# A change to a kernel

A Trainium2 kernel in Tile for eight cores. Each change is traced through the code before it is run; then its result is given, and at the end why.

## The inputs

From the reference program:

~~~python
kernel_name = 'mk_xattn_seq_d2_seqx_r2_c9be3d'
~~~

The reference program's inputs, by name, type and shape, before any split over the cores:

~~~text
x: bfloat16 [8, 100, 512]
ctx_1024: bfloat16 [8, 722, 512]
L0_xattn_wq: bfloat16 [512, 512]
L0_xattn_bq: bfloat16 [512]
L0_xattn_wk: bfloat16 [512, 512]
L0_xattn_bk: bfloat16 [512]
L0_xattn_wv: bfloat16 [512, 512]
L0_xattn_bv: bfloat16 [512]
L0_xattn_wo: bfloat16 [512, 512]
L0_xattn_bo: bfloat16 [512]
L0_xattn_ln1_g: bfloat16 [512]
L0_xattn_ln1_b: bfloat16 [512]
L0_xattn_ln2_g: bfloat16 [512]
L0_xattn_ln2_b: bfloat16 [512]
L0_xattn_w1: bfloat16 [512, 2048]
L0_xattn_b1: bfloat16 [2048]
L0_xattn_w2: bfloat16 [2048, 512]
L0_xattn_b2: bfloat16 [512]
L1_xattn_Wq: bfloat16 [512, 1024]
L1_xattn_Wk: bfloat16 [512, 1024]
L1_xattn_Wv: bfloat16 [512, 1024]
L1_xattn_Wfc: bfloat16 [1024, 512]
L1_xattn_gamma: bfloat16 [512]
L1_xattn_beta: bfloat16 [512]
~~~

## The kernel

This version passes the check below.

~~~python
from concourse import mybir
BF = mybir.dt.bfloat16
F32 = mybir.dt.float32
ACT = mybir.ActivationFunctionType
OP = mybir.AluOpType
AX = mybir.AxisListType
ENG = mybir.EngineType
SQ, SK, E = 100, 722, 512
SKP = 768
KT = 6
KN = [128] * 5 + [82]
TABLE = "natural_log_exp_and_others"
def input_shard_spec():
    b = ("core_a", "core_b", "hbm")
    return {"x": (b, None, None), "ctx_1024": (b, None, None)}
def kernel(tc, ins, outs):
    nc = tc.nc
    from contextlib import ExitStack
    with ExitStack() as es:
        cst = es.enter_context(tc.sbuf_pool(name="cst", bufs=1))
        wk_ = es.enter_context(tc.sbuf_pool(name="work", bufs=3))
        ps1 = es.enter_context(tc.psum_pool(name="ps1", bufs=2))
        psS = es.enter_context(tc.psum_pool(name="psS", bufs=4))
        es.enter_context(tc.manual_schedule(engines={ENG.PE, ENG.Activation, ENG.DVE}))
        def T(shape, dt, name):
            return cst.tile(shape, dt, name=name)
        def P1T():
            return ps1.tile([128, 2, 512], F32, name="p1")
        def S(shape=(128, 512), dt=F32):
            return psS.tile(list(shape), dt, name="s")
        craw = T([128, KT, E], BF, "craw")
        xs = T([128, E], BF, "xs")
        ctx = ins["ctx_1024"]
        for t in range(2):
            nc.sync.dma_start(out=craw[:, t, :], in_=ctx[0, t * 128 : t * 128 + 128, :])
        def wtile(key, kt, n):
            return T([128, kt, n], BF, "w_" + key), ins[key][:, :].rearrange("(k p) n -> p k n", p=128)
        wk, wk_d = wtile("L0_xattn_wk", 4, 512)
        wq, wq_d = wtile("L0_xattn_wq", 4, 512)
        wv, wv_d = wtile("L0_xattn_wv", 4, 512)
        wo, wo_d = wtile("L0_xattn_wo", 4, 512)
        w1, w1_d = wtile("L0_xattn_w1", 4, 2048)
        w2, w2_d = wtile("L0_xattn_w2", 16, 512)
        Wk = [T([128, 4, 512], BF, f"Wk{i}") for i in range(2)]
        Wk_d = ins["L1_xattn_Wk"][:, :].rearrange("(k p) n -> p k n", p=128)
        Wq, Wq_d = wtile("L1_xattn_Wq", 4, 1024)
        Wv, Wv_d = wtile("L1_xattn_Wv", 4, 1024)
        Wf, Wf_d = wtile("L1_xattn_Wfc", 8, 512)
        nc.sync.dma_start(out=Wv[:, :, 0:512], in_=Wv_d[:, :, 0:512])
        nc.sync.dma_start(out=craw[:, 2:5, :], in_=ctx[0, 256:640, :].rearrange("(t p) d -> p t d", p=128))
        nc.sync.dma_start(out=craw[:82, 5, :], in_=ctx[0, 640:722, :])
        nc.sync.dma_start(out=xs[:SQ, :], in_=ins["x"][0, :, :])
        nc.sync.dma_start(out=Wk[0][:], in_=Wk_d[:, :, 0:512])
        nc.sync.dma_start(out=wk[:], in_=wk_d)
        nc.sync.dma_start(out=wq[:], in_=wq_d)
        nc.sync.dma_start(out=wv[:], in_=wv_d)
        nc.sync.dma_start(out=Wk[1][:], in_=Wk_d[:, :, 512:1024])
        nc.sync.dma_start(out=Wv[:, :, 512:1024], in_=Wv_d[:, :, 512:1024])
        nc.sync.dma_start(out=wo[:], in_=wo_d)
        nc.sync.dma_start(out=w1[:], in_=w1_d)
        nc.sync.dma_start(out=w2[:], in_=w2_d)
        nc.sync.dma_start(out=Wq[:], in_=Wq_d)
        nc.sync.dma_start(out=Wf[:], in_=Wf_d)
        prmA = T([16, 128], BF, "prmA")
        prmB = T([24, 128], BF, "prmB")
        for i, nme in enumerate(["ln1_g", "ln1_b", "bk", "bq"]):
            nc.scalar.dma_start(out=prmA[4 * i : 4 * i + 4, :], in_=ins["L0_xattn_" + nme][:].rearrange("(a b) -> a b", b=128))
        nc.scalar.preload_act_table_set(TABLE)
        ident = T([128, 128], BF, "ident")
        nc.gpsimd.memset(ident[:], 0.0)
        nc.gpsimd.affine_select(
            out=ident[:], in_=ident[:], compare_op=OP.not_equal, fill=1.0, base=0, pattern=[[-1, 128]], channel_multiplier=1
        )
        ones = T([1, 128], BF, "ones")
        nc.gpsimd.memset(ones[:], 1.0)
        eps_t = {}
        for e in (1e-5, 1e-6):
            t = T([128, 1], F32, "eps%d" % len(eps_t))
            nc.gpsimd.memset(t[:], e)
            eps_t[e] = t
        mv = T([128, KT + 1, 2], F32, "mv")
        nc.gpsimd.memset(mv[:], 1.0)
        def bload(key):
            t = T([128, E], BF, "b_" + key)
            nc.gpsimd.dma_start(out=t[:], in_=ins[key][:].partition_broadcast(128))
            return t
        bvB = bload("L0_xattn_bv")
        for i, (nme, r0, nr) in enumerate([("ln2_g", 0, 4), ("ln2_b", 4, 4), ("b1", 8, 16)]):
            nc.gpsimd.dma_start(out=prmB[r0 : r0 + nr, :], in_=ins["L0_xattn_" + nme][:].rearrange("(a b) -> a b", b=128))
        K0T = T([128, 4, SKP], BF, "K0T")
        Q0T = T([128, 4, SQ], BF, "Q0T")
        V0 = T([128, KT, 16, 33], BF, "V0")
        K1T = T([128, 8, SKP], BF, "K1T")
        V1 = T([128, KT, 16, 65], BF, "V1")
        Q1T = T([128, 8, SQ], BF, "Q1T")
        nc.gpsimd.memset(K0T[:, :, SK:SKP], 0.0)
        nc.gpsimd.memset(K1T[:, :, SK:SKP], 0.0)
        nc.gpsimd.memset(V0[:, :, :, 32:33], 1.0)
        nc.gpsimd.memset(V1[:, :, :, 64:65], 1.0)
        sel0 = T([128, 128], BF, "sel0")
        nc.gpsimd.memset(sel0[:], 0.0)
        sel1 = T([128, 128], BF, "sel1")
        nc.gpsimd.memset(sel1[:], 0.0)
        for r in range(4):
            nc.gpsimd.memset(sel0[32 * r : 32 * r + 1, :], 1.0)
        for r in range(2):
            nc.gpsimd.memset(sel1[64 * r : 64 * r + 1, :], 1.0)
        NM = 4
        ms = []
        for i in range(NM):
            m = T([128, 128], BF, f"m{i}")
            nc.gpsimd.memset(m[:], 0.0)
            ms.append(m)
        NP = 3
        pTs = []
        for i in range(NP):
            p = T([128, 2, KT, 128], BF, f"pT{i}")
            nc.gpsimd.memset(p[:, :, :, SQ:128], 0.0)
            pTs.append(p)
        rows = T([1, 2, E], BF, "rows")
        nc.gpsimd.dma_start(out=rows[:, 0, :], in_=ins["L0_xattn_bo"][:].unsqueeze(0))
        b2B = bload("L0_xattn_b2")
        gaB = bload("L1_xattn_gamma")
        beB = bload("L1_xattn_beta")
        def rstd_of(out, var, eps):
            nc.scalar.activation(out, var, ACT.Ln, bias=eps_t[eps][: var.shape[0], :])
            nc.scalar.activation(out, out, ACT.Exp, scale=-0.5)
        st = T([128, KT + 1, 6], F32, "st")
        rs = T([128, KT + 1, 1], F32, "rs")
        cn = T([128, KT, E], BF, "cn")
        xn = T([128, E], BF, "xn")
        cT = T([128, 4, SK], BF, "cT")
        nT = T([128, 4, SK], BF, "nT")
        def ln_stats(i, src, n):
            nc.vector.bn_stats(st[:n, i, :], src)
            nc.vector.bn_aggr(mv[:n, i, :], st[:n, i, :])
        def ln_apply(i, dst, src, n):
            nc.vector.tensor_scalar(dst, src, mv[:n, i, 0:1], rs[:n, i, :], OP.subtract, OP.mult)
        HK = [(0, 384), (384, 338)]
        def raw_tr(t):
            n = KN[t]
            ps = S((128, 4, 128), BF)
            for d in range(4):
                nc.tensor.transpose(ps[:, d, :n], craw[:n, t, d * 128 : (d + 1) * 128], ident[:n, :n])
            nc.scalar.copy(cT[:, :, t * 128 : t * 128 + n], ps[:, :, :n])
        def ln_tr(hf, d, eng):
            k0, kw = HK[hf]
            ps = S((128, 384), BF)
            for t in range(3 * hf, 3 * hf + 3):
                n = KN[t]
                nc.tensor.transpose(
                    ps[:, t * 128 - k0 : t * 128 - k0 + n], cn[:n, t, d * 128 : (d + 1) * 128], ident[:n, :n]
                )
            if eng == 0:
                nc.vector.tensor_scalar(nT[:, d, k0 : k0 + kw], ps[:, :kw], G1[:, d : d + 1], B1[:, d : d + 1], OP.mult, OP.add)
            else:
                nc.scalar.activation(
                    nT[:, d, k0 : k0 + kw], ps[:, :kw], ACT.Identity, bias=B1[:, d : d + 1], scale=G1[:, d : d + 1]
                )
        def transp4(dst, src, scale=None, bias=None):
            ps = S((128, 4, 128), BF)
            for d in range(4):
                nc.tensor.transpose(ps[:, d, :SQ], src[:SQ, d * 128 : (d + 1) * 128], ident[:SQ, :SQ])
            if scale is None:
                nc.vector.tensor_copy(dst[:], ps[:, :, :SQ])
            else:
                for d in range(4):
                    nc.vector.tensor_scalar(
                        dst[:, d, :], ps[:, d, :SQ], scale[:, d : d + 1], bias[:, d : d + 1], OP.mult, OP.add
                    )
        def kproj(ps, j, w, src, hf):
            for d in range(4):
                nc.tensor.matmul(
                    ps, w[:, d, j * 128 : (j + 1) * 128], src[:, d, hf * 361 : hf * 361 + 361], start=d == 0, stop=d == 3
                )
        def k1_full(j):
            ps = P1T()
            for hf in range(2):
                kproj(ps[:, hf, :361], j % 4, Wk[j // 4], cT, hf)
            nc.scalar.copy(K1T[:, j, 0:SK].rearrange("p (h k) -> p h k", h=2), ps[:, :, :361])
        def k1_half(j, hf):
            ps = S()
            kproj(ps[:, :361], j % 4, Wk[j // 4], cT, hf)
            nc.scalar.copy(K1T[:, j, hf * 361 : hf * 361 + 361], ps[:, :361])
        def k0_half(j, hf):
            ps = S()
            kproj(ps[:, :361], j, wk, nT, hf)
            nc.scalar.activation(K0T[:, j, hf * 361 : hf * 361 + 361], ps[:, :361], ACT.Identity, bias=BK[:, j : j + 1])
        def v1_half(t, hf):
            n = KN[t]
            ps = S()
            for d in range(4):
                nc.tensor.matmul(
                    ps[:n, :], cT[:, d, t * 128 : t * 128 + n], Wv[:, d, hf * 512 : hf * 512 + 512], start=d == 0, stop=d == 3
                )
            nc.scalar.copy(V1[:n, t, hf * 8 : hf * 8 + 8, 0:64], ps[:n, :].rearrange("p (h e) -> p h e", e=64))
        def v0_one(t, _):
            n = KN[t]
            ps = S()
            for d in range(4):
                nc.tensor.matmul(ps[:n, :], nT[:, d, t * 128 : t * 128 + n], wv[:, d, :], start=d == 0, stop=d == 3)
            nc.vector.tensor_tensor(
                V0[:n, t, :, 0:32],
                ps[:n, :].rearrange("p (h e) -> p h e", e=32),
                bvB[:n, :].rearrange("p (h e) -> p h e", e=32),
                OP.add,
            )
        def q_proj(dst, w, src, g, bias):
            ps = S((128, 4, 128), F32)
            for j in range(4):
                for d in range(4):
                    nc.tensor.matmul(
                        ps[:, j, :SQ], w[:, d, (g + j) * 128 : (g + j + 1) * 128], src[:, d, :], start=d == 0, stop=d == 3
                    )
            if bias is None:
                nc.vector.tensor_copy(dst[:, g : g + 4, :], ps[:, :, :SQ])
            else:
                nc.vector.tensor_tensor(
                    dst[:, g : g + 4, :], ps[:, :, :SQ], bias.unsqueeze(2).to_broadcast([128, 4, SQ]), OP.add
                )
        fill = []
        def filler(k=1):
            for _ in range(k):
                if fill:
                    f, a, b = fill.pop(0)
                    f(a, b)
        warm = T([128, 512], BF, "warm")
        nc.vector.memset(warm[:], 0.0)
        wps = S()
        for i in range(7):
            nc.tensor.matmul(wps[:], warm[:, 0:128], warm[:])
        for t in range(2):
            ln_stats(t, craw[:, t, :], 128)
            raw_tr(t)
        v1_half(0, 0)
        v1_half(1, 0)
        for t in range(2, 5):
            ln_stats(t, craw[:, t, :], 128)
            if t == 2:
                rstd_of(rs[:, 0:3, 0], mv[:, 0:3, 1], 1e-5)
            raw_tr(t)
        v1_half(2, 0)
        for t in range(3):
            ln_apply(t, cn[:, t, :], craw[:, t, :], 128)
        ln_stats(5, craw[:82, 5, :], 82)
        raw_tr(5)
        v1_half(3, 0)
        v1_half(4, 0)
        ln_stats(6, xs[:SQ, :], SQ)
        pA_ps = S((128, 16), BF)
        nc.tensor.transpose(pA_ps[:, :16], prmA[:16, :], ident[:16, :16])
        PA = T([128, 16], F32, "PA")
        nc.vector.tensor_copy(PA[:], pA_ps[:, :16])
        G1, B1, BK, BQ = [PA[:, 4 * i : 4 * i + 4] for i in range(4)]
        rstd_of(rs[:, 3:7, 0], mv[:, 3:7, 1], 1e-5)
        for t in range(3, 6):
            ln_apply(t, cn[: KN[t], t, :], craw[: KN[t], t, :], KN[t])
        ln_apply(6, xn[:SQ, :], xs[:SQ, :], SQ)
        v1_half(5, 0)
        for d in range(4):
            ln_tr(0, d, d % 2)
        k1_full(0)
        for d in range(4):
            ln_tr(1, d, d % 2)
        xnT = T([128, 4, SQ], BF, "xnT")
        transp4(xnT, xn, G1, B1)
        k1_full(1)
        k0_half(0, 0)
        k0_half(0, 1)
        q_proj(Q0T, wq, xnT, 0, BQ)
        k1_full(2)
        OT0 = T([128, 4, SQ], BF, "OT0")
        OT1 = T([128, 8, SQ], BF, "OT1")
        class Attn:
            def __init__(self, L):
                self.L = L
                self.QT, self.KT_, self.V, self.OT = (Q0T, K0T, V0, OT0) if L == 0 else (Q1T, K1T, V1, OT1)
                self.dh = 32 if L == 0 else 64
                self.R = 4 if L == 0 else 2
                self.sel = sel0 if L == 0 else sel1
                self.scale = 1.0 / 32**0.5 if L == 0 else 1.0 / 8.0
                self.copy = nc.scalar.copy if L else nc.vector.tensor_copy
                self.mT = {}
                self.oq = None
                self.ready = None
            def loc(self, p, k):
                h = 2 * p + k
                return h // self.R, (h % self.R) * self.dh
            def p1(self, p, k):
                j, a = self.loc(p, k)
                m = ms[p % NM]
                tl = P1T()
                for hf in range(2):
                    yield nc.tensor.matmul(
                        tl[:SQ, hf, :361],
                        self.QT[a : a + self.dh, j, :],
                        self.KT_[a : a + self.dh, j, hf * 361 : hf * 361 + 361],
                    )
                nc.vector.tensor_reduce(m[:SQ, a : a + 1], tl[:SQ, :, :361], AX.XY, OP.max, negate=True)
            def mt(self, p):
                m = ms[p % NM]
                ps = S((128, 128), BF)
                nc.tensor.transpose(ps[:, :SQ], m[:SQ, :], ident[:SQ, :SQ])
                mT = wk_.tile([128, SQ], BF, name="mT")
                self.copy(mT[:], ps[:, :SQ])
                self.mT[p] = mT
            def p2(self, p, k, h, s=None):
                j, a = self.loc(p, k)
                dh = self.dh
                if s is None:
                    s = S()
                for i in range(3):
                    kt = 3 * h + i
                    yield nc.tensor.matmul(
                        s[:, i * SQ : (i + 1) * SQ],
                        self.KT_[a : a + dh, j, kt * 128 : kt * 128 + 128],
                        self.QT[a : a + dh, j, :],
                        start=i == 0,
                        stop=False,
                    )
                yield nc.tensor.matmul(
                    s[:, : 3 * SQ],
                    self.sel[a : a + dh, :],
                    self.mT[p][a : a + dh, :].unsqueeze(1).to_broadcast([dh, 3, SQ]),
                    start=False,
                    stop=True,
                )
                nc.scalar.activation(
                    pTs[p % NP][:, k, 3 * h : 3 * h + 3, :SQ],
                    s[:, : 3 * SQ].rearrange("p (k q) -> p k q", q=SQ),
                    ACT.Exp,
                    scale=self.scale,
                )
            def av(self, p):
                dh = self.dh
                w = dh + 1
                o = S((128, 2, w))
                for k in range(2):
                    h = 2 * p + k
                    for kt in range(KT):
                        n = KN[kt]
                        nc.tensor.matmul(
                            o[:, k, :], pTs[p % NP][:n, k, kt, :], self.V[:n, kt, h, :], start=kt == 0, stop=kt == KT - 1
                        )
                pg = 1 if self.L else 2
                if p % pg == 0:
                    self.oq = wk_.tile([128, 2 * pg, dh], BF, name=f"oq{self.L}")
                c = 2 * (p % pg)
                ri = wk_.tile([128, 2], F32, name="ri")
                nc.vector.reciprocal(ri[:SQ, :], o[:SQ, :, dh])
                nc.vector.tensor_tensor(
                    self.oq[:SQ, c : c + 2, :], o[:SQ, :, 0:dh], ri[:SQ, :].unsqueeze(2).to_broadcast([SQ, 2, dh]), OP.mult
                )
                if p % pg == pg - 1:
                    self.ready = (p // pg, self.oq)
            def fin(self):
                if self.ready is None:
                    return
                j, oq = self.ready
                self.ready = None
                ps = S((128, 128), BF)
                nc.tensor.transpose(ps[:, :SQ], oq[:SQ].rearrange("p h e -> p (h e)"), ident[:SQ, :SQ])
                self.copy(self.OT[:, j, :], ps[:, :SQ])
        def inter(*gens):
            gens = [g for g in gens if g is not None]
            while gens:
                for g in list(gens):
                    try:
                        next(g)
                    except StopIteration:
                        gens.remove(g)
        fill += [(k0_half, 1, 0), (k0_half, 1, 1)] + [(v0_one, t, 0) for t in range(3)]
        fill += [(k0_half, 2, 0), (k0_half, 2, 1)] + [(v0_one, t, 0) for t in range(3, 6)]
        fill += [(k0_half, 3, 0), (k0_half, 3, 1)]
        fill += [(k1_half, j, hf) for j in range(3, 8) for hf in range(2)]
        fill += [(v1_half, t, 1) for t in range(KT)]
        A = Attn(0)
        lag = 3
        NF0 = [(1, 1), (1, 2), (1, 1), (1, 2), (1, 1), (1, 1), (1, 1), (1, 1), (1, 0), (1, 0), (1, 0), (0, 0)]
        for b in range(8 + lag + 1):
            has1, c, d = b < 8, b - lag, b - lag - 1
            has2 = 0 <= c < 8
            inter(
                A.p1(b, 0) if has1 else None,
                A.p2(c, 0, 0) if has2 else None,
                A.p2(c, 1, 0) if has2 else None,
            )
            if 0 <= b - 1 < 8:
                A.mt(b - 1)
            A.fin()
            filler(NF0[b][0])
            inter(
                A.p1(b, 1) if has1 else None,
                A.p2(c, 0, 1) if has2 else None,
                A.p2(c, 1, 1) if has2 else None,
            )
            if 0 <= d < 8:
                A.av(d)
            filler(NF0[b][1])
        psx = P1T()
        psx = psx[:, 0, :]
        nc.tensor.matmul(psx[:SQ, :], ident[:SQ, :SQ], xs[:SQ, :], start=True, stop=False)
        nc.tensor.matmul(psx[:SQ, :], ones[0:1, :SQ], rows[0:1, 0, :], start=False, stop=False)
        for j in range(3):
            nc.tensor.matmul(psx[:SQ, :], OT0[:, j, :], wo[:, j, :], start=False, stop=False)
        A.fin()
        filler(1)
        nc.tensor.matmul(psx[:SQ, :], OT0[:, 3, :], wo[:, 3, :], start=False, stop=True)
        PB = T([128, 24], F32, "PB")
        st2 = T([128, 6], F32, "st2")
        mv2 = T([128, 2], F32, "mv2")
        rs2 = T([128, 1], F32, "rs2")
        yn = T([128, E], BF, "yn")
        nc.vector.bn_stats(st2[:SQ, :], psx[:SQ, :])
        nc.vector.bn_aggr(mv2[:SQ, :], st2[:SQ, :])
        rstd_of(rs2[:SQ, :], mv2[:SQ, 1:2], 1e-5)
        pB_ps = S((128, 24), BF)
        nc.tensor.transpose(pB_ps[:, :24], prmB[:24, :], ident[:24, :24])
        nc.vector.tensor_copy(PB[:], pB_ps[:, :24])
        filler(3)
        G2, B2, BH = PB[:, 0:4], PB[:, 4:8], PB[:, 8:24]
        nc.vector.tensor_scalar(yn[:SQ, :], psx[:SQ, :], mv2[:SQ, 0:1], rs2[:SQ, :], OP.subtract, OP.mult)
        ynT = T([128, 4, SQ], BF, "ynT")
        nc.scalar.preload_act_table(ACT.Gelu)
        transp4(ynT, yn, G2, B2)
        x1b = T([128, E], F32, "x1b")
        nc.vector.tensor_tensor(x1b[:SQ, :], psx[:SQ, :], b2B[:SQ, :], OP.add)
        hT = T([128, 16, SQ], BF, "hT")
        for g in range(4):
            ps = S((128, 4, 128))
            for j in range(4):
                i = 4 * g + j
                for d in range(4):
                    nc.tensor.matmul(
                        ps[:, j, :SQ], w1[:, d, i * 128 : (i + 1) * 128], ynT[:, d, :], start=d == 0, stop=d == 3
                    )
            for j in range(4):
                i = 4 * g + j
                nc.scalar.activation(hT[:, i, :], ps[:, j, :SQ], ACT.Gelu, bias=BH[:, i : i + 1])
        ps = S()
        for i in range(16):
            nc.tensor.matmul(ps[:SQ, :], hT[:, i, :], w2[:, i, :], start=i == 0, stop=i == 15)
        nc.scalar.preload_act_table_set(TABLE)
        x2 = T([128, E], F32, "x2")
        x2h = T([128, E], BF, "x2h")
        x2l = T([128, E], BF, "x2l")
        nc.vector.tensor_tensor(x2h[:SQ, :], ps[:SQ, :], x1b[:SQ, :], OP.add)
        x2T = T([128, 4, SQ], BF, "x2T")
        filler(2)
        transp4(x2T, x2h)
        nc.vector.tensor_tensor(x2[:SQ, :], ps[:SQ, :], x1b[:SQ, :], OP.add)
        nc.gpsimd.tensor_tensor(x2l[:SQ, :], x2[:SQ, :], x2h[:SQ, :], OP.subtract)
        q_proj(Q1T, Wq, x2T, 0, None)
        q_proj(Q1T, Wq, x2T, 4, None)
        A = Attn(1)
        lag = 2
        NF1 = [(1, 1), (1, 1), (1, 0)]
        while len(fill) > 5:
            filler(1)
        for b in range(8):
            c, d = b - lag, b - lag - 1
            has2 = c >= 0
            inter(A.p1(b, 0), A.p2(c, 1, 0) if has2 else None)
            if b < 3:
                filler(NF1[b][0])
            if b >= 1:
                A.mt(b - 1)
            A.fin()
            if d >= 0:
                A.av(d)
            inter(A.p1(b, 1), A.p2(c, 0, 0) if has2 else None)
            if has2:
                inter(A.p2(c, 0, 1), A.p2(c, 1, 1))
            if b < 3:
                filler(NF1[b][1])
        psz = P1T()
        psz = psz[:, 0, :]
        def fc(j):
            nc.tensor.matmul(psz[:SQ, :], OT1[:, j, :], Wf[:, j, :], start=False, stop=j == 7)
        inter(A.p2(6, 0, 0), A.p2(6, 1, 0))
        A.mt(7)
        A.fin()
        A.av(5)
        nc.tensor.matmul(psz[:SQ, :], ident[:SQ, :SQ], x2h[:SQ, :], start=True, stop=False)
        inter(A.p2(6, 0, 1), A.p2(6, 1, 1))
        nc.tensor.matmul(psz[:SQ, :], ident[:SQ, :SQ], x2l[:SQ, :], start=False, stop=False)
        for j in range(3):
            fc(j)
        inter(A.p2(7, 0, 0), A.p2(7, 1, 0))
        A.fin()
        tl = P1T()
        inter(A.p2(7, 0, 1, tl[:, 0, :]), A.p2(7, 1, 1, tl[:, 1, :]))
        A.av(6)
        fc(3)
        fc(4)
        A.fin()
        A.av(7)
        fc(5)
        fc(6)
        A.fin()
        fc(7)
        st3 = T([128, 6], F32, "st3")
        mv3 = T([128, 2], F32, "mv3")
        rs3 = T([128, 1], F32, "rs3")
        nc.vector.bn_stats(st3[:SQ, :], psz[:SQ, :])
        nc.vector.bn_aggr(mv3[:SQ, :], st3[:SQ, :])
        rstd_of(rs3[:SQ, :], mv3[:SQ, 1:2], 1e-6)
        zn = T([128, E], F32, "zn")
        nc.vector.scalar_tensor_tensor(zn[:SQ, :], psz[:SQ, :], mv3[:SQ, 0:1], gaB[:SQ, :], OP.subtract, OP.mult)
        mine = T([128, E], BF, "mine")
        nc.vector.scalar_tensor_tensor(mine[:SQ, :], zn[:SQ, :], rs3[:SQ, :], beB[:SQ, :], OP.mult, OP.add)
        every = T([128, 8, E], BF, "every")
        with tc.collective(replica_groups=[list(range(8))], shared_outs=[every[:SQ]], sems=1) as cc:
            (recv,) = cc.sems
            inc = cc.remote_dma_broadcast_einops(every[:SQ], mine[:SQ, :], remote_sem=recv, repeat="R p f -> S p R f")
            cc.wait_inc(recv, inc, acquire=[every[:SQ]])
        nc.sync.dma_start(out=outs[0][:, :, :].rearrange("r p f -> p r f"), in_=every[:SQ])
~~~

## The check

Each version is built for the chip and then run in the instruction-level simulator with its race detector on. The run must end, and the outputs must be finite and agree with the reference within bounds. A version can fail by a data race, a semaphore race, a deadlock, NaN or inf, wrong values, a read of memory that it has not written, or a refusal by the build. The simulator fills memory that was never written with NaN and refuses most reads of bytes that still belong to an earlier tile. Tile gives a tile its slot at its first write; tiles of one tag take their slots in the order in which the code first writes them, while other ready work may be reordered; a deadlock over slots is found when the kernel is built. The race detector takes semaphore waits and drains, with what follows from them, as order. Queue order serves between TensorE's matmuls and transposes, except in the row-tile case below; on another engine it does not order a compute instruction's write after an earlier compute instruction's read, whatever the distance. It also counts as data races, when nothing orders them, two engines on one PSUM bank and 32-partition quadrant, reads included; two matmuls from different row tiles of one tiling mode into one bank and quadrant; and two Pool instructions in which different Q7 cores both read or both write the same 16 partitions, the cores being counted from each operand's start partition. A wait on an engine's compute instruction covers its earlier compute instructions. Most reads of SBUF or PSUM bytes last written under another tensor's name are refused, padding included.

## Change 1, to the kernel above

~~~diff
--- before.py
+++ after.py
@@ -31,8 +31,10 @@
         craw = T([128, KT, E], BF, "craw")
         xs = T([128, E], BF, "xs")
         ctx = ins["ctx_1024"]
-        for t in range(2):
-            nc.sync.dma_start(out=craw[:, t, :], in_=ctx[0, t * 128 : t * 128 + 128, :])
+        nc.sync.dma_start(out=craw[:, 0, :], in_=ctx[0, 0:128, :])
+        nc.scalar.dma_start(out=craw[:, 1, :], in_=ctx[0, 128:256, :])
+        nc.scalar.dma_start(out=craw[:, 2, :], in_=ctx[0, 256:384, :])
+        nc.scalar.dma_start(out=craw[:, 3:5, :], in_=ctx[0, 384:640, :].rearrange("(t p) d -> p t d", p=128))
         def wtile(key, kt, n):
             return T([128, kt, n], BF, "w_" + key), ins[key][:, :].rearrange("(k p) n -> p k n", p=128)
         wk, wk_d = wtile("L0_xattn_wk", 4, 512)
@@ -46,8 +48,8 @@
         Wq, Wq_d = wtile("L1_xattn_Wq", 4, 1024)
         Wv, Wv_d = wtile("L1_xattn_Wv", 4, 1024)
         Wf, Wf_d = wtile("L1_xattn_Wfc", 8, 512)
-        nc.sync.dma_start(out=Wv[:, :, 0:512], in_=Wv_d[:, :, 0:512])
-        nc.sync.dma_start(out=craw[:, 2:5, :], in_=ctx[0, 256:640, :].rearrange("(t p) d -> p t d", p=128))
+        for i in range(2):
+            nc.sync.dma_start(out=Wv[:, 2 * i : 2 * i + 2, 0:512], in_=Wv_d[:, 2 * i : 2 * i + 2, 0:512])
         nc.sync.dma_start(out=craw[:82, 5, :], in_=ctx[0, 640:722, :])
         nc.sync.dma_start(out=xs[:SQ, :], in_=ins["x"][0, :, :])
         nc.sync.dma_start(out=Wk[0][:], in_=Wk_d[:, :, 0:512])
@@ -63,8 +65,6 @@
         nc.sync.dma_start(out=Wf[:], in_=Wf_d)
         prmA = T([16, 128], BF, "prmA")
         prmB = T([24, 128], BF, "prmB")
-        for i, nme in enumerate(["ln1_g", "ln1_b", "bk", "bq"]):
-            nc.scalar.dma_start(out=prmA[4 * i : 4 * i + 4, :], in_=ins["L0_xattn_" + nme][:].rearrange("(a b) -> a b", b=128))
         nc.scalar.preload_act_table_set(TABLE)
         ident = T([128, 128], BF, "ident")
         nc.gpsimd.memset(ident[:], 0.0)
@@ -80,6 +80,8 @@
             eps_t[e] = t
         mv = T([128, KT + 1, 2], F32, "mv")
         nc.gpsimd.memset(mv[:], 1.0)
+        for i, nme in enumerate(["ln1_g", "ln1_b", "bk", "bq"]):
+            nc.gpsimd.dma_start(out=prmA[4 * i : 4 * i + 4, :], in_=ins["L0_xattn_" + nme][:].rearrange("(a b) -> a b", b=128))
         def bload(key):
             t = T([128, E], BF, "b_" + key)
             nc.gpsimd.dma_start(out=t[:], in_=ins[key][:].partition_broadcast(128))
@@ -142,7 +144,7 @@
             ps = S((128, 4, 128), BF)
             for d in range(4):
                 nc.tensor.transpose(ps[:, d, :n], craw[:n, t, d * 128 : (d + 1) * 128], ident[:n, :n])
-            nc.scalar.copy(cT[:, :, t * 128 : t * 128 + n], ps[:, :, :n])
+            (nc.vector.tensor_copy if t < 2 else nc.scalar.copy)(cT[:, :, t * 128 : t * 128 + n], ps[:, :, :n])
         def ln_tr(hf, d, eng):
             k0, kw = HK[hf]
             ps = S((128, 384), BF)
@@ -227,25 +229,26 @@
         warm = T([128, 512], BF, "warm")
         nc.vector.memset(warm[:], 0.0)
         wps = S()
-        for i in range(7):
+        for i in range(5):
             nc.tensor.matmul(wps[:], warm[:, 0:128], warm[:])
-        for t in range(2):
+        raw_tr(0)
+        raw_tr(1)
+        for t in range(3):
             ln_stats(t, craw[:, t, :], 128)
-            raw_tr(t)
         v1_half(0, 0)
         v1_half(1, 0)
-        for t in range(2, 5):
-            ln_stats(t, craw[:, t, :], 128)
-            if t == 2:
-                rstd_of(rs[:, 0:3, 0], mv[:, 0:3, 1], 1e-5)
-            raw_tr(t)
+        raw_tr(2)
+        raw_tr(3)
         v1_half(2, 0)
+        rstd_of(rs[:, 0:3, 0], mv[:, 0:3, 1], 1e-5)
+        raw_tr(4)
+        v1_half(3, 0)
+        raw_tr(5)
+        v1_half(4, 0)
         for t in range(3):
             ln_apply(t, cn[:, t, :], craw[:, t, :], 128)
-        ln_stats(5, craw[:82, 5, :], 82)
-        raw_tr(5)
-        v1_half(3, 0)
-        v1_half(4, 0)
+        for t in range(3, 6):
+            ln_stats(t, craw[: KN[t], t, :], KN[t])
         ln_stats(6, xs[:SQ, :], SQ)
         pA_ps = S((128, 16), BF)
         nc.tensor.transpose(pA_ps[:, :16], prmA[:16, :], ident[:16, :16])
@@ -375,27 +378,22 @@
         fill += [(k1_half, j, hf) for j in range(3, 8) for hf in range(2)]
         fill += [(v1_half, t, 1) for t in range(KT)]
         A = Attn(0)
-        lag = 3
-        NF0 = [(1, 1), (1, 2), (1, 1), (1, 2), (1, 1), (1, 1), (1, 1), (1, 1), (1, 0), (1, 0), (1, 0), (0, 0)]
-        for b in range(8 + lag + 1):
-            has1, c, d = b < 8, b - lag, b - lag - 1
+        NF0 = [(2, 2), (2, 2), (1, 1), (1, 1), (1, 1), (1, 1), (1, 1), (1, 1), (1, 1), (0, 0)]
+        for b in range(10):
+            has1, c, d = b < 8, b - 1, b - 2
             has2 = 0 <= c < 8
-            inter(
-                A.p1(b, 0) if has1 else None,
-                A.p2(c, 0, 0) if has2 else None,
-                A.p2(c, 1, 0) if has2 else None,
-            )
-            if 0 <= b - 1 < 8:
-                A.mt(b - 1)
+            for k in range(2):
+                inter(
+                    A.p1(b, k) if has1 else None,
+                    A.p2(c, 0, k) if has2 else None,
+                    A.p2(c, 1, k) if has2 else None,
+                )
             A.fin()
+            if d >= 0:
+                A.av(d)
             filler(NF0[b][0])
-            inter(
-                A.p1(b, 1) if has1 else None,
-                A.p2(c, 0, 1) if has2 else None,
-                A.p2(c, 1, 1) if has2 else None,
-            )
-            if 0 <= d < 8:
-                A.av(d)
+            if has1:
+                A.mt(b)
             filler(NF0[b][1])
         psx = P1T()
         psx = psx[:, 0, :]
@@ -453,46 +451,33 @@
         q_proj(Q1T, Wq, x2T, 0, None)
         q_proj(Q1T, Wq, x2T, 4, None)
         A = Attn(1)
-        lag = 2
-        NF1 = [(1, 1), (1, 1), (1, 0)]
-        while len(fill) > 5:
-            filler(1)
+        inter(A.p1(0, 0))
         for b in range(8):
-            c, d = b - lag, b - lag - 1
-            has2 = c >= 0
-            inter(A.p1(b, 0), A.p2(c, 1, 0) if has2 else None)
-            if b < 3:
-                filler(NF1[b][0])
+            inter(A.p1(b, 1))
             if b >= 1:
                 A.mt(b - 1)
             A.fin()
-            if d >= 0:
-                A.av(d)
-            inter(A.p1(b, 1), A.p2(c, 0, 0) if has2 else None)
-            if has2:
-                inter(A.p2(c, 0, 1), A.p2(c, 1, 1))
-            if b < 3:
-                filler(NF1[b][1])
+            if b >= 2:
+                A.av(b - 2)
+            filler(1)
+            if b >= 1:
+                inter(A.p2(b - 1, 0, 0), A.p2(b - 1, 1, 0))
+                inter(A.p2(b - 1, 0, 1), A.p2(b - 1, 1, 1))
+            if b < 7:
+                inter(A.p1(b + 1, 0))
         psz = P1T()
         psz = psz[:, 0, :]
         def fc(j):
             nc.tensor.matmul(psz[:SQ, :], OT1[:, j, :], Wf[:, j, :], start=False, stop=j == 7)
-        inter(A.p2(6, 0, 0), A.p2(6, 1, 0))
+        nc.tensor.matmul(psz[:SQ, :], ident[:SQ, :SQ], x2h[:SQ, :], start=True, stop=False)
         A.mt(7)
         A.fin()
-        A.av(5)
-        nc.tensor.matmul(psz[:SQ, :], ident[:SQ, :SQ], x2h[:SQ, :], start=True, stop=False)
-        inter(A.p2(6, 0, 1), A.p2(6, 1, 1))
+        A.av(6)
         nc.tensor.matmul(psz[:SQ, :], ident[:SQ, :SQ], x2l[:SQ, :], start=False, stop=False)
-        for j in range(3):
+        inter(A.p2(7, 0, 0), A.p2(7, 1, 0))
+        inter(A.p2(7, 0, 1), A.p2(7, 1, 1))
+        for j in range(5):
             fc(j)
-        inter(A.p2(7, 0, 0), A.p2(7, 1, 0))
-        A.fin()
-        tl = P1T()
-        inter(A.p2(7, 0, 1, tl[:, 0, :]), A.p2(7, 1, 1, tl[:, 1, :]))
-        A.av(6)
-        fc(3)
-        fc(4)
         A.fin()
         A.av(7)
         fc(5)
~~~

### Trace

1. The hunks in order.
 - a: the `craw` loads for t=1 to 4 move to the scalar queue, and t=0 stays on sync.
 - b: the first half of `Wv` is loaded in two pieces, and the old `craw[:, 2:5]` load goes.
 - c: the `prmA` loads move from scalar to gpsimd.
 - d: `raw_tr` evacuates t<2 on VectorE, into `cT` from PSUM tag "s".
 - e: the prologue has 5 warm matmuls and a new order of `ln_stats`, `raw_tr`, `v1_half` and `rstd_of`.
 - f: the layer 0 loop now has 10 trips. `p2` lags by 1, `av` lags by 2, `mt(b)` is in the same trip, and `NF0` is new. It touches `fill`, `ms`, `mT`, `pTs`, `K0T`, `V0`, and tags "p1" and "s".
 - g: the layer 1 loop and the tail are rewritten, over `psz`, `OT1`, `pTs` and `mT`.

2. Loads (a, b). The new writes are `craw[:, 0]`, `craw[:, 1]`, `craw[:, 2]`, `craw[:, 3:5]`, and the kept `craw[:82, 5, :]`. Every row that is read is covered: 0 to 4 in full, 5 up to partition 82. `Wv[:, 2*i : 2*i+2, 0:512]` for i=0,1 covers d=0..3. None of them casts or accumulates, so an HWDGE queue may carry them. Each waits on nothing earlier. Closed.

3. `prmA` (c). Four gpsimd DMAs fill rows 0..15, and the first reader is the transpose of `prmA[:16, :]` into `pA_ps`, later in the text. The name and bytes match, and Tile gives that read its wait. Closed.

4. `raw_tr` on VectorE (d). `tensor_copy` reads a bf16 PSUM tile and writes `cT` in SBUF. The Trainium skill's PSUM page allows VectorE reads of any dtype at element alignment. Each tile "s" is its own bank, and the copy waits for the four transposes. Closed.

5. Prologue order (e).
 - `ln_stats(0..2)` writes `mv[:, 0:3]`, then `rstd_of(rs[:, 0:3, 0], ...)` follows, then `ln_apply` for 0..2.
 - `ln_stats(3..5)` and `ln_stats(6, ...)` precede `rstd_of(rs[:, 3:7, 0], ...)`. Rows of `mv` that the short tiles leave hold 1.0 from the memset.
 - `v1_half(t, 0)` follows `raw_tr(t)` for each of t=0..5: `v1_half(3, 0)` comes after `raw_tr(3)`, `v1_half(4, 0)` after `raw_tr(4)`, and `v1_half(5, 0)` later still. Closed.

6. Layer 0 slots (f). In trip b, each `inter` first writes one "p1" tile and two "s" tiles. "p1" has 2 slots of 2 banks, and "s" has 4 slots of 1 bank: 8 banks in all. Each "s" tile is released by its exp, and each "p1" by its reduce. At b=2, k=0: `p1(2,0)`, `p2(1,0,0)` and `p2(1,1,0)` need `mT[1]`, written by `mt(1)` at the end of trip 1. No generator needs a slot released only by a later instruction. Closed.

7. `pTs` and `ms`. `p2(c)` writes `pTs[c % 3]` in trip c+1 and `av(c)` reads it in trip c+2, while trip c+4 is the next writer of that buffer. Both k and both halves of h are issued in trip c+1, since `for k in range(2)` passes k as h. `mt(b)` follows both `p1(b, 0)` and `p1(b, 1)`, so both maxima are in `ms[b % 4]`. Closed.

8. `fill` has 2+3+2+3+2+10+6 = 28 entries. Its head by index is: 0 k0(1,0), 1 k0(1,1), 2 v0(0), 3 v0(1), 4 v0(2), 5 k0(2,0), 6 k0(2,1), 7 v0(3), 8 v0(4), 9 v0(5), 10 k0(3,0), 11 k0(3,1). `NF0` now sums to 4+4+7*2 = 22, and `filler(1)`, `filler(3)` and `filler(2)` take the other 6. The list is empty before layer 1, so all of K1 and V1 is issued and removing the `while len(fill) > 5` loop loses nothing.

9. Is K0T ready? Pair p uses j = 2p//4. j=1 is first read at b=2, after indices 0 and 1 went in trip 0. j=2 is first read at b=4, and its entries 5 and 6 went in trip 1. j=3 is first read at b=6. Trip 2 pops indices 8 and 9, and trip 3 pops 10 and 11. Closed.

10. Is V0 ready? `av(d)` runs from d=0 at b=2, and it stands before `filler(NF0[b][0])` in the trip.
 - b=0: pops 0,1, then after `mt(0)` pops 2,3.
 - b=1: pops 4,5, then after `mt(1)` pops 6,7. Eight are gone, the last being v0(3).
 - b=2: `A.av(0)` comes next, before any pop of this trip.
 It runs `for kt in range(KT)` up to kt=5 with `self.V[:n, kt, h, :]`, that is `V0[:128, 4, 0, :]` and `V0[:82, 5, 0, :]`, 33 columns each. The writers of columns 0..31 at t=4 and t=5 are `v0_one(4, 0)` and `v0_one(5, 0)`, indices 8 and 9. They are popped after `av(0)` and after `mt(2)` in trip 2.

11. Could anything else have written those bytes? `nc.gpsimd.memset(V0[:, :, :, 32:33], 1.0)` fills only column 32. `v0_one` is the only other writer, and no direct call precedes the loop. Could the schedule put the later write first? The dependency is taken from the code's order: `v0_one(4, 0)` is a write after that read and waits for it. Under `manual_schedule` for PE, moreover, its matmuls stay behind.

12. Cross-check with the passing code: there `av(0)` ran at b=4, after 2+3+2+3 pops and one more in the same trip, 11 in all, so indices 8 and 9 were gone. The new schedule has 8. The disagreement is real.

13. Consequence: the matmuls for kt=4 and kt=5 of heads 0 and 1 take NaN-filled columns 0..31. If execution went on, `o`, `oq` and then `OT0[:, 0, :]` would be NaN. From trip 3 on, `av` finds all of V0.

14. Layer 0 fins: `av(1)` is in trip 3 with its fin in trip 4, and `av(7)` in trip 9 is finished by the `A.fin()` after the `psx` loop. `OT0` 0..2 are ready before `for j in range(3)`. Closed.

15. Layer 1 (g).
 - `p1(0,0)` precedes the loop. Trip b issues `p1(b,1)`, `mt(b-1)`, fin, `av(b-2)`, `p2(b-1)` and `p1(b+1,0)`. `av(b-2)` follows `p2(b-2)` of the previous trip.
 - In the tail, fin writes `OT1` 5, `av(6)` follows, and `fc(0..4)` reads only finished columns. The next fin gives 6, `av(7)` follows, then `fc(5)` and `fc(6)`, and the last fin precedes `fc(7)`.
 - The x2h matmul with `start=True` opens `psz`, which owns its "p1" slot. The x2l matmul follows. Closed.

16. The only fault found is step 10, and it is certain on every schedule. The forecast is a first failure at `av(0)`, by a read of V0 columns that nothing has written. Because the fill value is NaN, the same event could instead be reported as NaN on the way. The cause is the never-written read.

Verdict before the run: it reads memory that it has not written, or goes out of bounds (chance of passing: 3 in 100).

### Result

The version read memory that it had not written, or went out of bounds.

~~~text
concourse.bass_interp.WorkerFailure: Worker process crashed during simulation: 1 (exit code 1), 2 (exit code 1), 3 (exit code 1), 4 (exit code 1), 5 (exit code 1), 6 (exit code 1), 7 (exit code 1), 8 (exit code 1)
Worker 1 raised RuntimeError: Attempt to read data for sbuf tensor V0_167 (id: 29) accessed memory that's partially uninitialized
(The other workers' errors are in this exception's `raised`, and on stderr.)
~~~

## Trying a fix

Step 10 found this: the V0_167 of the message is `V0`, whose t=4 and t=5 columns `av(0)` reads in trip 2 after only 8 pops. A repair can pop indices 8 and 9 before that; `NF0` is where the shortfall lies.

~~~diff
--- before.py
+++ after.py
@@ -379,5 +379,5 @@
         fill += [(v1_half, t, 1) for t in range(KT)]
         A = Attn(0)
-        NF0 = [(2, 2), (2, 2), (1, 1), (1, 1), (1, 1), (1, 1), (1, 1), (1, 1), (1, 1), (0, 0)]
+        NF0 = [(2, 3), (2, 3), (0, 0), (1, 1), (1, 1), (1, 1), (1, 1), (1, 1), (1, 1), (0, 0)]
         for b in range(10):
             has1, c, d = b < 8, b - 1, b - 2
~~~

Trips 0 and 1 now pop five entries each, so indices 0 to 9, all of `v0_one` included, precede `av(0)`. Trip 2 pops none and the sum stays 22, so `fill` still empties before layer 1. Indices 10 and 11 go in trip 3, ahead of their first use at b=6. Each filler frees its own "s" tile by its evacuation, so no slot cycle appears. The remaining risk is a second fault in the rewritten loops that the early stop hid. Chance of passing: 90 in 100.

The patched version passed the check.

The run confirms the recount: with ten entries popped in trips 0 and 1, the uninitialized read is gone and no second fault shows; the patched version was not run on a chip. It cures the fault, since the writers now precede the reader. Trip 2 gives up its two fillers. Moving `filler(NF0[b][0])` ahead of `A.av(d)` would not be enough with the counts of change 1: `NF0[2][0]` is 1, so only index 8 would be popped before `av(0)`. That count would have to be 2 as well (not run). The loads and the layer 1 rewrite had no run of their own.

## Why change 1 failed

The rule that decides is that memory must be written before it is read. It comes from the message and the check. In the kernel before the change a lag of 3 protected these lines: `av(0)` ran in trip 4, after the last `v0_one` had been popped. By the code, a chip would be harmed too: heads 0 and 1 would use whatever those SBUF bytes held (not run).

The trace in hindsight. The forecast was right. Step 10 decided it, and steps 11 and 12 held up. The recounts in step 8, of the entries, of the pops from `NF0` and of the later ones, are correct.

Step 13 is loose: "`OT0[:, 0, :]` would be NaN". Heads 0 and 1 fill 64 of the 128 columns of that `oq`; heads 2 and 3 come from `av(1)`. In `o`, too, the last column of each head is the sum taken over column 32 of `V0`, which was written. Whether the transpose spreads NaN is not run.

Step 6 is wrong in one detail: `p1(2,0)` does not need `mT[1]`. It reads `QT` and `KT_`; the two `p2` generators read `mT[1]`. Its conclusion stands.

The result settles the open choice in step 16: an uninitialized read rather than NaN. The patched version, with only the counts in `NF0` altered, supports the closings of the loads, the prologue and the layer 1 rewrite, as far as the simulator shows.

To carry over. When a software-pipelined loop is given another lag, order or number of pops while the producers of its operands are popped from a shared filler list, count the pops before the first consumer and compare them with the list place of the last producer it reads.
